# A change to a kernel

A Trainium2 kernel in Tile for eight cores. Each change is traced through the code before it is run; then its result is given, and at the end why.

## The inputs

From the reference program:

~~~python
kernel_name = 'mk_recurrent_d2_jaxref_r8_69b37c'
~~~

The reference program's inputs, by name, type and shape, before any split over the cores:

~~~text
L0_attn_x: bfloat16 [8, 512, 128]
L0_attn_Wq: bfloat16 [128, 128]
L0_attn_bq: bfloat16 [128]
L0_attn_Wk: bfloat16 [128, 128]
L0_attn_bk: bfloat16 [128]
L0_attn_Wv: bfloat16 [128, 128]
L0_attn_bv: bfloat16 [128]
L0_ffn_gate: bfloat16 [128, 8]
L0_ffn_W1: bfloat16 [8, 128, 256]
L0_ffn_b1: bfloat16 [8, 256]
L0_ffn_W2: bfloat16 [8, 256, 128]
L0_ffn_b2: bfloat16 [8, 128]
L1_attn_norm_w: bfloat16 [128]
L1_attn_in_proj_w: bfloat16 [512, 128]
L1_attn_conv_w: bfloat16 [256, 4]
L1_attn_conv_b: bfloat16 [256]
L1_attn_x_proj_w: bfloat16 [40, 256]
L1_attn_dt_proj_w: bfloat16 [256, 8]
L1_attn_dt_proj_b: bfloat16 [256]
L1_attn_A_log: bfloat16 [256, 16]
L1_attn_D: bfloat16 [256]
L1_attn_out_proj_w: bfloat16 [128, 256]
L1_ffn_centroids: bfloat16 [8, 128]
L1_ffn_gamma: bfloat16 [8, 128]
L1_ffn_beta: bfloat16 [8, 128]
L1_ffn_W1: bfloat16 [8, 512, 128]
L1_ffn_b1: bfloat16 [8, 512]
L1_ffn_W2: bfloat16 [8, 128, 512]
L1_ffn_b2: bfloat16 [8, 128]
~~~

## The kernel

This version passes the check below. Parts that the changes do not touch are left out, as marked.

~~~python
import concourse.bass as bass
from concourse import mybir
from concourse.masks import make_identity
from contextlib import ExitStack
F32 = mybir.dt.float32
BF = mybir.dt.bfloat16
HF = mybir.dt.float16
AF = mybir.ActivationFunctionType
OP = mybir.AluOpType
AX = mybir.AxisListType
EPS = 1e-5
NEG = -1.0e30
T, D, TB = 512, 128, 4
E0, H0 = 8, 256
E1, F1 = 8, 512
DI, NS = 256, 16
def input_shard_spec():
    return {"L0_attn_x": (("core_a", "core_b", "hbm"), None, None)}
def kernel(tc, ins, outs):
    nc = tc.nc
    V, S, G, PE, SP = nc.vector, nc.scalar, nc.gpsimd, nc.tensor, nc.sync
    out = outs[0]
    with ExitStack() as ctx:
        cst = ctx.enter_context(tc.tile_pool(name="cst", bufs=1))
        wk = ctx.enter_context(tc.tile_pool(name="wk", bufs=1))
        rot = ctx.enter_context(tc.tile_pool(name="rot", bufs=4))
        pp = ctx.enter_context(tc.tile_pool(name="pp", bufs=1, space=bass.MemoryType.PSUM))
        flip, solo = [0], [False]
        def ps(name, tag=None, shape=(128, 512), dt=F32):
# ... lines 30 to 36 stand in the diff
        def con(shape, dt, name):
            return cst.tile(shape, dt, name=name)
        def mm(o, a, b, start=True, stop=True):
            PE.matmul(o, lhsT=a, rhs=b, start=start, stop=stop, skip_group_check=True)
        ctx.enter_context(tc.manual_schedule())
        S.preload_act_table_set("exp_and_others")
        wrm = con([128, T], BF, "wrm")
        V.memset(wrm[:], 0.0)
        def zpad(n, name, eng=V):
            t = con([128, n], BF, name)
            eng.memset(t[:], 0.0)
            return t
        vecs = zpad(128, "vecs")
        b20 = zpad(128, "b20")
        bvr = zpad(128, "bvr")
        idb = con([128, 128], BF, "idb")
        make_identity(nc, idb[:])
        cgb = zpad(128, "cgb")
        xpn = zpad(DI, "xpn")
        cbr = zpad(DI, "cbr")
        b11 = zpad(F1, "b11")
        b21 = zpad(128, "b21")
        nhalf = con([128, 4], F32, "nhalf")
        V.memset(nhalf[:], -0.5)
        xb = sb([128, TB, D], BF, "xb")
        gateb, wq, wkk, wv = con([128, E0], BF, "gateb"), con([128, 128], BF, "wq"), con([128, 128], BF, "wkk"), con([128, 128], BF, "wv")
        bqc = con([128, 1], BF, "bqc")
        w10 = con([128, E0, H0], BF, "w10")
        w20 = con([128, E0, 2, 128], BF, "w20")
        winp = con([128, 4, 128], BF, "winp")
        cwb = con([128, 2, 4], BF, "cwb")
        wout = con([128, DI], BF, "wout")
        dtp = con([128, 2, 8], BF, "dtp")
# ... lines 70 to 76 stand in the diff
        S.dma_start(out=bqc[:], in_=ins["L0_attn_bq"][:].rearrange("(h o) -> h o", o=1))
        S.dma_start(out=wv[:], in_=ins["L0_attn_Wv"][:, :])
        G.dma_start(out=vecs[0:16, :], in_=ins["L0_ffn_b1"][:, :].rearrange("e (j h) -> (e j) h", h=128))
        G.dma_start(out=vecs[16:17, :], in_=ins["L1_attn_norm_w"][:].rearrange("(o h) -> o h", o=1))
        G.dma_start(out=vecs[17:19, :], in_=ins["L1_attn_dt_proj_b"][:].rearrange("(o h) -> o h", o=2))
        G.dma_start(out=vecs[19:21, :], in_=ins["L1_attn_D"][:].rearrange("(o h) -> o h", o=2))
        for q in range(2):
            SP.dma_start(out=w10[:, q * 4:q * 4 + 4, :], in_=ins["L0_ffn_W1"][q * 4:q * 4 + 4, :, :].rearrange("e d h -> d e h"))
        ones = con([128, T], BF, "ones")
        V.memset(ones[:], 1.0)
        SP.dma_start(out=bvr[0:1, :], in_=ins["L0_attn_bv"][:].rearrange("(o h) -> o h", o=1))
        SP.dma_start(out=cwb[:], in_=ins["L1_attn_conv_w"][:, :].rearrange("(i e) k -> e i k", e=128))
        SP.dma_start(out=cgb[0:8, :], in_=ins["L1_ffn_centroids"][:, :])
        SP.dma_start(out=cgb[8:16, :], in_=ins["L1_ffn_gamma"][:, :])
        SP.dma_start(out=cgb[16:24, :], in_=ins["L1_ffn_beta"][:, :])
        SP.dma_start(out=xpn[0:40, :], in_=ins["L1_attn_x_proj_w"][:, :])
        SP.dma_start(out=winp[:], in_=ins["L1_attn_in_proj_w"][:, :].rearrange("(i e) d -> e i d", e=128))
        SP.dma_start(out=dtp[:], in_=ins["L1_attn_dt_proj_w"][:, :].rearrange("(i e) k -> e i k", e=128))
        SP.dma_start(out=b20[0:8, :], in_=ins["L0_ffn_b2"][:, :])
        for q in range(2):
            SP.dma_start(out=w20[:, q * 4:q * 4 + 4, :, :], in_=ins["L0_ffn_W2"][q * 4:q * 4 + 4, :, :].rearrange("e (j h) d -> h e j d", h=128))
        SP.dma_start(out=wout[:], in_=ins["L1_attn_out_proj_w"][:, :])
        SP.dma_start(out=alog[:], in_=ins["L1_attn_A_log"][:, :].rearrange("(i e) k -> e i k", e=128))
        SP.dma_start(out=cbr[0:1, :], in_=ins["L1_attn_conv_b"][:].rearrange("(o h) -> o h", o=1))
        SP.dma_start(out=b11[0:8, :], in_=ins["L1_ffn_b1"][:, :])
        SP.dma_start(out=b21[0:8, :], in_=ins["L1_ffn_b2"][:, :])
        SP.dma_start_transpose(out=w11t[:], in_=ins["L1_ffn_W1"][:, :, :].rearrange("e f d -> (e f) d"))
        SP.dma_start_transpose(out=w21t[:], in_=ins["L1_ffn_W2"][:, :, :].rearrange("e d f -> (e d) f"))
        idh = con([128, 128], HF, "idh")
        G.tensor_copy(idh[:], idb[:])
        def warm(n, N=512):
            p = ps("pwarm", "acc")
            for _ in range(n):
                mm(p[:, 0:N], wrm[:, 0:128], wrm[:, 0:N])
        warm(5)
# ... lines 112 to 118 left out
        stats(mv0, xb, "l0", range(TB))
        r0 = sb([128, TB], F32, "r0")
        ve0 = sb([128, TB], F32, "ve0")
        V.tensor_scalar(ve0[:], mv0[:, :, 1], EPS, None, op0=OP.add)
        G.tensor_tensor(r0[:], ve0[:], nhalf[:], op=OP.pow)
        negi = con([128, 128], BF, "negi")
        G.tensor_scalar(negi[:], idb[:], NEG, 1.0, op0=OP.mult, op1=OP.mult)
        id2 = con([128, 128, 2], HF, "id2")
        G.tensor_copy(id2[:], idb[:].unsqueeze(2).to_broadcast([128, 128, 2]))
        pxr = ps("pxr")
        for t in range(TB):
            mm(pxr[:, t * 128:(t + 1) * 128], xb[:, t, :], idb[:])
        warm(3, 256)
        xtr = sb([128, T], BF, "xtr")
        S.copy(xtr[:], pxr[:])
        xn = sb([128, TB, D], HF, "xn")
        for t in range(TB):
            V.tensor_scalar(xn[:, t, :], xb[:, t, :], mv0[:, t, 0:1], r0[:, t:t + 1], op0=OP.subtract, op1=OP.mult)
# ... lines 137 to 157 left out
        vcol = con([128, 24], F32, "vcol")
# ... lines 159 to 161 left out
        def b3(a):
            return a.unsqueeze(2).to_broadcast([128, TB, 8])
        def gating():
            lg = sb([128, TB, 8], F32, "lg")
            V.tensor_tensor(lg[:], plg[:, 32:40].unsqueeze(1).to_broadcast([128, TB, 8]), b3(mv0[:, :, 0]), op=OP.mult)
# ... lines 167 to 170 left out
            V.tensor_tensor(dl[:], lg[:], b3(m1[:]), op=OP.subtract)
            V.tensor_tensor(dl[:], dl[:], b3(r0[:]), op=OP.mult)
            ex0 = sb([128, TB, 8], F32, "ex0")
            S.activation(ex0[:], dl[:], AF.Exp)
            eq = sb([128, TB, 8], F32, "eq")
            V.tensor_scalar(eq[:], dl[:], 0.0, NEG, op0=OP.is_ge, op1=OP.mult)
            V.tensor_tensor(eq[:], eq[:], dl[:], op=OP.add)
# ... lines 178 to 180 left out
            V.tensor_tensor(mk[:], dl[:], b3(m2[:]), op=OP.is_ge)
            yield
            V.tensor_tensor(mk[:], mk[:], ex0[:], op=OP.mult)
            ssum = sb([128, TB], F32, "ssum")
            V.tensor_reduce(ssum[:], mk[:], axis=AX.X, op=OP.add)
            zsum = sb([128, TB], F32, "zsum")
            V.tensor_reduce(zsum[:], ex0[:], axis=AX.X, op=OP.add)
            V.scalar_tensor_tensor(ssum[:], zsum[:], 1e-12, ssum[:], op0=OP.mult, op1=OP.max)
            V.reciprocal(ssum[:], ssum[:])
            V.tensor_tensor(wgt[:], mk[:], b3(ssum[:]), op=OP.mult)
            V.tensor_copy(wgp[:, :, 0:8], wgt[:])
            yield
        wgt = sb([128, TB, 8], F32, "wgt")
        wgp = sb([128, TB, 128], HF, "wgp")
        G.memset(wgp[:], 0.0)
        ohp = sb([128, TB, 128], HF, "ohp")
        amp = sb([128, TB, 128], HF, "amp")
        G.memset(ohp[:], 0.0)
        G.memset(amp[:], 0.0)
        cdg = con([128, 2, 4, 128], BF, "cdg")
        cw32 = con([128, 2, 4], F32, "cw32")
        G.tensor_copy(cw32[:], cwb[:])
        for i in range(2):
            for k in range(4):
                G.tensor_scalar(cdg[:, i, k, :], idb[:], cw32[:, i, k:k + 1], 1.0, op0=OP.mult, op1=OP.mult)
        ddg = con([128, 2, 128], HF, "ddg")
        for i in range(2):
            G.tensor_scalar(ddg[:, i, :], idb[:], vcol[:, 19 + i:20 + i], 0.5, op0=OP.mult, op1=OP.mult)
        cvw = con([128, 2, 4, 128], HF, "cvw")
        zw, wot = con([128, 2, 128], HF, "zw"), con([128, 2, 128], HF, "wot")
        xpt = con([128, 2, 128], HF, "xpt")
        dtpt = con([128, DI], BF, "dtpt")
        cgt = con([128, 24], F32, "cgt")
        centh = con([128, 8], BF, "centh")
        wdt = con([128, 2, DI], HF, "wdt")
        dtpp = con([128, 2, 128], BF, "dtpp")
        G.memset(dtpp[:], 0.0)
        G.tensor_copy(dtpp[:, :, 0:8], dtp[:])
        xpz = con([128, DI], BF, "xpz")
        G.memset(xpz[:], 0.0)
        G.tensor_copy(xpz[0:8, :], xpn[0:8, :])
        G.memset(xpt[:], 0.0)
        def prep1():
# ... lines 224 to 230 stand in the diff
                mm(p[:, i * 128:(i + 1) * 128], winp[:, 2 + i, :], idb[:])
                mm(p[:, 256 + i * 128:384 + i * 128], wout[:, i * 128:(i + 1) * 128], idb[:])
            S.mul(zw[:].rearrange("p i d -> p (i d)"), p[:, 0:256], vcol[:, 16:17])
            S.mul(wot[:].rearrange("p i d -> p (i d)"), p[:, 256:512], 0.5)
            p = ps("pxp")
            for i in range(2):
                mm(p[:, i * 128:(i + 1) * 128], xpn[:, i * 128:(i + 1) * 128], idb[:])
                mm(p[:, 256 + i * 128:384 + i * 128], dtpp[:, i, :], idb[:])
            S.copy(dtpt[:], p[:, 256:512])
            S.mul(xpt[:, :, 0:40], p[:, 0:256].rearrange("p (i d) -> p i d", d=128)[:, :, 0:40], 0.5)
        def prep3():
            p = ps("pwd")
            for i in range(2):
                mm(p[:, i * 256:(i + 1) * 256], xpz[:, i * 128:(i + 1) * 128], dtpt[:])
            S.mul(wdt[:].rearrange("p i d -> p (i d)"), p[:], 0.5)
        def prep0():
            p = ps("pcg")
            mm(p[:, 0:128], cgb[:], idb[:])
            V.tensor_copy(cgt[:], p[:, 0:24])
        nega = con([128, 2, NS], F32, "nega")
        a0 = sb([128, E0, 2, T], HF, "a0", "big")
        l1n = [0]
        DV = (6, 8, 9, 11, 12, 14)
        def l1(n, dve=()):
            for _ in range(n):
# ... lines 256 to 258 left out
                p = ps("pu0")
                mm(p[:], w10[:, e, j * 128:(j + 1) * 128], xnt[:])
                bcol = vcol[:, k:k + 1]
                if k in dve:
                    V.tensor_scalar(a0[:, e, j, :], p[:], bcol, 0.0, op0=OP.add, op1=OP.max)
                else:
                    S.activation(a0[:, e, j, :], p[:], AF.Relu, bias=bcol)
        warm(3, 256)
        pg = ps("pg")
        mm(pg[:], mqk[:], xnt[:])
        gT = sb([128, T], HF, "gT")
        S.activation(gT[:], pg[:], AF.Identity, bias=ccol[:])
        gt = gating()
        next(gt)
        l1(2)
        nmx = sb([128, TB], BF, "nmx")
        for lb in range(TB):
            sl = slice(lb * 128, (lb + 1) * 128)
            p = ps("psc")
            mm(p[:], gT[:, sl], xnt[:], True, False)
            mm(p[:, sl], idb[:], negi[:], False, True)
            V.tensor_reduce(nmx[:, lb:lb + 1], p[:], axis=AX.X, op=OP.max, negate=True)
        pvv = ps("pvv")
        for t in range(TB):
            sl = slice(t * 128, (t + 1) * 128)
            mm(pvv[:, sl], xnt[:, sl], wvt[:], True, False)
            mm(pvv[:, sl], ones[:, 0:128], bvr[:], False, True)
        v1 = sb([128, TB, 129], HF, "v1")
        G.memset(v1[:, :, 128:129], 1.0)
        S.copy(v1[:, :, 0:128], pvv[:].rearrange("p (t d) -> p t d", d=128))
        prep0()
        G.tensor_copy(centh[:], cgt[:, 0:8])
        w11g = con([128, E1, F1], HF, "w11g")
        bet8 = con([128, E1, 128], BF, "bet8")
        G.memset(bet8[:], 0.0)
        for e in range(E1):
            G.tensor_copy(bet8[:, e, e:e + 1], cgt[:, 16 + e:17 + e])
        b1f = con([128, F1], HF, "b1f")
        def b1fold():
            p = ps("pb1")
            for e in range(E1):
                mm(p[:], bet8[:, e, :], w11t[:, 0, e * F1:(e + 1) * F1], e == 0, False)
            mm(p[:], idb[:], b11[:], False, True)
            S.copy(b1f[:], p[:])
        for e in range(E1):
# ... lines 304 to 310 stand in the diff
            mm(p[:], xnt[:, sl], gT[:], True, False)
            mm(p[:, sl], idb[:], negi[:], False, False)
            for lb in range(TB):
                mm(p[:, lb * 128:(lb + 1) * 128], nmx[:, lb:lb + 1].to_broadcast([128, 128]), idb[:], False, lb == TB - 1)
            S.activation(pt[:, mb, :], p[:], AF.Exp)
            l1(2, DV)
        l1(3, DV)
        pwt = ps("pwt")
        for t in range(TB):
            mm(pwt[:, t * 128:(t + 1) * 128], wgp[:, t, :], idh[:])
        wgT = sb([128, T], HF, "wgT")
# ... lines 322 to 329 stand in the diff
                    for mb in range(TB):
                        mm(pk[:, q * 129:(q + 1) * 129], pt[:, mb, lb * 128:(lb + 1) * 128], v1[:, mb, :], mb == 0, mb == TB - 1)
                pv3 = pk[:, 0:258].rearrange("p (t d) -> p t d", d=129)
                V.reciprocal(rs[:, 2 * k:2 * k + 2], pv3[:, :, 128])
                for q in range(2):
                    lb = 2 * k + q
                    V.tensor_scalar(att[:, lb, :], pv3[:, q, 0:128], rs[:, lb:lb + 1], 0.5, op0=OP.mult, op1=OP.mult)
        pmoe = ps("pmoe", "acc")
        x1 = sb([128, TB, D], F32, "x1")
        mv1 = sb([128, TB, 2], F32, "mv1")
        va = sb([128, TB], F32, "va")
        rr = sb([128, TB], F32, "rr")
# ... lines 342 to 348 stand in the diff
            while len(pend) > keep:
                t, hf, yw = pend.pop(0)
# ... lines 351 to 357 stand in the diff
                p = ps("py0")
                for e4 in range(4):
                    e = hf * 4 + e4
# ... lines 361 to 366 stand in the diff
                                    wgt[:, t, hf * 4:hf * 4 + 4].unsqueeze(2).to_broadcast([128, 4, 128]), op=OP.mult)
                else:
# ... lines 369 to 379 stand in the diff
            xv = x1[:, ts, :].rearrange("p t d -> p (t d)")
            V.scalar_tensor_tensor(xv, th0[:, cs], 1.0, pmoe[:, cs], op0=OP.add, op1=OP.mult)
            V.tensor_tensor(xv, xv, att[:, ts, :].rearrange("p t d -> p (t d)"), op=OP.mult)
            V.tensor_tensor(xv, xv, xb[:, ts, :].rearrange("p t d -> p (t d)"), op=OP.add)
# ... lines 384 to 681 stand in the diff
~~~

## The check

Each version is built for the chip and then run in the instruction-level simulator with its race detector on. The run must end, and the outputs must be finite and agree with the reference within bounds. A version can fail by a data race, a semaphore race, a deadlock, NaN or inf, wrong values, a read of memory that it has not written, or a refusal by the build. The simulator fills memory that was never written with NaN and refuses most reads of bytes that still belong to an earlier tile. Tile gives a tile its slot at its first write; tiles of one tag take their slots in the order in which the code first writes them, while other ready work may be reordered; a deadlock over slots is found when the kernel is built.

## Change 1, to the kernel above

~~~diff
--- before.py
+++ after.py
@@ -30,7 +30,7 @@
             if tag is None:
                 flip[0] += 1
                 tag = "pa" if solo[0] or flip[0] % 2 else "pb"
-            bufs = {"pa": 3, "pb": 3, "acc": 2}[tag]
+            bufs = {"pa": 3, "pb": 2, "acc": 3}[tag]
             return pp.tile(list(shape), dt, name=name, tag=tag, bufs=bufs)
         def sb(shape, dt, name, tag=None):
             return wk.tile(shape, dt, name=name, tag=tag or name)
@@ -70,7 +70,7 @@
         alog = con([128, 2, NS], BF, "alog")
         w11t = con([128, 1, E1 * F1], BF, "w11t")
         w21t = con([128, 4, E1 * 128], BF, "w21t")
-        SP.dma_start(out=xb[:], in_=ins["L0_attn_x"][0, :, :].rearrange("(p tb) d -> p tb d", tb=TB))
+        SP.dma_start(out=xb[:].rearrange("p (h q) d -> p h (q d)", h=2), in_=ins["L0_attn_x"][0, :, :].rearrange("(h p q) d -> p h (q d)", h=2, q=2))
         S.dma_start(out=gateb[:], in_=ins["L0_ffn_gate"][:, :])
         SP.dma_start(out=wkk[:], in_=ins["L0_attn_Wk"][:, :])
         S.dma_start(out=wq[:], in_=ins["L0_attn_Wq"][:, :])
@@ -224,7 +224,7 @@
             for i in range(2):
                 p = ps("pcw")
                 mm(p[:], winp[:, i, :], cdg[:, i, :, :].rearrange("p k d -> p (k d)"))
-                S.mul(cvw[:, i, :, :].rearrange("p k d -> p (k d)"), p[:], vcol[:, 16:17])
+                V.tensor_scalar(cvw[:, i, :, :].rearrange("p k d -> p (k d)"), p[:], vcol[:, 16:17], None, op0=OP.mult)
         def prep2():
             p = ps("pzw")
             for i in range(2):
@@ -304,7 +304,7 @@
             G.tensor_scalar(w11g[:, e, :], w11t[:, 0, e * F1:(e + 1) * F1], cgt[:, 8 + e:9 + e], 1.0, op0=OP.mult, op1=OP.mult)
         l1(3)
         next(gt)
-        pt = sb([128, TB, T], HF, "pt")
+        pt = sb([128, TB, T], HF, "pt", "pt")
         for mb in range(TB):
             sl = slice(mb * 128, (mb + 1) * 128)
             p = ps("pst")
@@ -322,8 +322,8 @@
         S.copy(wgT[:], pwt[:])
         rs = sb([128, TB], F32, "rs")
         att = sb([128, TB, D], F32, "att")
-        def att_out():
-            for k in range(2):
+        def att_out(k):
+            if True:
                 pk = ps("patt")
                 for q in range(2):
                     lb = 2 * k + q
@@ -342,7 +342,7 @@
         hn = sb([128, TB, D], HF, "hn")
         hnt = sb([128, T + 4], HF, "hnt")
         G.memset(hnt[:, 0:4], 0.0)
-        hnr = hnt[:, 4:T + 4].rearrange("p (c b) -> p b c", b=TB)
+        hnr = hnt[:, 4:T + 4].rearrange("p (h c q) -> p h q c", h=2, q=2)
         th0 = sb([128, T], F32, "th0")
         pend = []
         def acc_flush(keep=0):
@@ -351,7 +351,7 @@
                 sl = slice(t * 128, (t + 1) * 128)
                 for e4 in range(4):
                     mm(pmoe[:, sl], idh[:], yw[:, e4, :], False, hf == 1 and e4 == 3)
-        def moe0_tb(t):
+        def moe0_tb(t, hook=None):
             sl = slice(t * 128, (t + 1) * 128)
             mm(pmoe[:, sl], wgT[:, sl], b20[:], t == 0, False)
             for hf in range(2):
@@ -361,6 +361,8 @@
                     for j in range(2):
                         mm(p[:, e4 * 128:(e4 + 1) * 128], a0[:, e, j, sl], w20[:, e, j, :], j == 0, j == 1)
                 acc_flush(1)
+                if hook is not None and hf == 1:
+                    hook()
                 yw = rot.tile([128, 4, 128], HF, name="yw")
                 if hf == 0:
                     V.tensor_tensor(yw[:], p[:].rearrange("p (e d) -> p e d", d=128),
@@ -369,11 +371,10 @@
                     for e4 in range(4):
                         S.mul(yw[:, e4, :], p[:, e4 * 128:(e4 + 1) * 128], wgt[:, t, 4 + e4:5 + e4])
                 pend.append((t, hf, yw))
+        ve1 = sb([128, TB], F32, "ve1")
+        rho = sb([128, TB], F32, "rho")
+        xn1 = sb([128, TB, D], HF, "xn1")
         def x1_half(k):
-            if k == 0:
-                acc_flush(2)
-            else:
-                acc_flush()
             cs = slice(k * 256, (k + 1) * 256)
             ts = slice(2 * k, 2 * k + 2)
             S.activation(th0[:, cs], pmoe[:, cs], AF.Tanh, scale=0.5)
@@ -384,298 +385,365 @@
             stats(mv1, x1, "l1", [2 * k, 2 * k + 1])
             V.tensor_scalar(va[:, ts], mv1[:, ts, 1], 1.0 + EPS, EPS * EPS, op0=OP.mult, op1=OP.add)
             G.tensor_tensor(rr[:, ts], va[:, ts], nhalf[:, ts], op=OP.pow)
+        def rho_half(k):
+            ts = slice(2 * k, 2 * k + 2)
+            G.tensor_scalar(ve1[:, ts], mv1[:, ts, 1], EPS, 1.0, op0=OP.add, op1=OP.mult)
+            G.tensor_tensor(rho[:, ts], ve1[:, ts], nhalf[:, ts], op=OP.pow)
+            G.tensor_tensor(rho[:, ts], rho[:, ts], va[:, ts], op=OP.mult)
+            G.tensor_tensor(rho[:, ts], rho[:, ts], rr[:, ts], op=OP.mult)
+            for t in (2 * k, 2 * k + 1):
+                G.tensor_scalar(xn1[:, t, :], hn[:, t, :], rho[:, t:t + 1], 1.0, op0=OP.mult, op1=OP.mult)
         def hn_half(k):
             for t in (2 * k, 2 * k + 1):
                 V.tensor_scalar(hn[:, t, :], x1[:, t, :], mv1[:, t, 0:1], rr[:, t:t + 1], op0=OP.subtract, op1=OP.mult)
         pht = [None]
         def ht_half(k):
-            if k == 0:
-                pht[0] = ps("pht")
+            pht[0] = ps("pht")
             for t in (2 * k, 2 * k + 1):
                 mm(pht[0][:, t * 128:(t + 1) * 128], hn[:, t, :], idh[:])
-            S.copy(hnr[:, 2 * k:2 * k + 2, :], pht[0][:, k * 256:(k + 1) * 256].rearrange("p (b c) -> p b c", b=2))
-        moe0_tb(0)
-        att_out()
-        moe0_tb(1)
-        prep1()
-        moe0_tb(2)
-        x1_half(0)
-        moe0_tb(3)
-        hn_half(0)
-        prep2()
-        x1_half(1)
-        ht_half(0)
-        prep3()
-        S.activation(nega[:], alog[:], AF.Exp)
-        V.tensor_scalar(nega[:], nega[:], -1.0, None, op0=OP.mult)
-        b1fold()
-        hn_half(1)
-        warm(6, 256)
-        ht_half(1)
-        xi = sb([128, 2, T], HF, "xi")
-        zs = sb([128, 2, T], HF, "zs")
-        zth, zsb, pz = [], [], []
-        for i in range(2):
+            S.copy(hnr[:, k, :, :], pht[0][:, k * 256:(k + 1) * 256].rearrange("p (b c) -> p b c", b=2))
+        K = 256
+        x1f = x1[:].rearrange("p t d -> p (t d)")
+        xi, zs, dlt, du, dut, bt, crep, pdt, pcb, pzz = {}, {}, {}, {}, {}, {}, {}, {}, {}, {}
+        bd = sb([128, 2, 8, 2, 128, 2], HF, "bd", "big")
+        zth, R = {}, {}
+        def front_a(k):
             p = ps("pz")
-            mm(p[:], zw[:, i, :], hnt[:, 4:T + 4])
-            a = sb([128, T], HF, "zth%d" % i)
-            S.activation(a[:], p[:], AF.Tanh, scale=0.5)
-            zth.append(a)
-            pz.append(p)
-        for i in range(2):
-            p = ps("pxi")
-            for k in range(4):
-                mm(p[:], cvw[:, i, k, :], hnt[:, 1 + k:1 + k + T], k == 0, False)
-            mm(p[:], cbr[:, i * 128:(i + 1) * 128], ones[:], False, True)
-            th = rot.tile([128, T], F32, name="th")
-            S.activation(th[:], p[:], AF.Tanh, scale=0.5)
-            V.scalar_tensor_tensor(xi[:, i, :], th[:], 1.0, p[:], op0=OP.add, op1=OP.mult)
-        S.preload_act_table_set("natural_log_exp_and_others")
-        def zcopy(i):
-            b = sb([128, T], HF, "zsb%d" % i)
-            S.copy(b[:], pz[i][:])
-            zsb.append(b)
-            G.tensor_tensor(zs[:, i, :], zth[i][:], zsb[i][:], op=OP.mult)
-            G.tensor_tensor(zs[:, i, :], zs[:, i, :], zsb[i][:], op=OP.add)
-        zcopy(0)
-        zcopy(1)
-        dlt = sb([128, 2, T], F32, "dlt")
-        du = sb([128, 2, T], HF, "du")
-        dut = sb([128, TB, DI], HF, "dut")
-        pdt = []
-        for i in range(2):
-            p = ps("pdt")
-            for j in range(2):
-                mm(p[:], wdt[:, j, i * 128:(i + 1) * 128], xi[:, j, :], j == 0, j == 1)
-            pdt.append(p)
-        pc = ps("pc")
-        for i in range(2):
-            mm(pc[:], xpt[:, i, :], xi[:, i, :], i == 0, i == 1)
-        pbt = ps("pbt")
-        for t in range(TB):
-            for i in range(2):
-                mm(pbt[:, t * 16:(t + 1) * 16], xi[:, i, t * 128:(t + 1) * 128], xpt[:, i, 8:24], i == 0, i == 1)
-        def softplus(i):
-            cl = rot.tile([128, T], F32, name="cl", tag="th")
-            V.tensor_scalar(cl[:], pdt[i][:], vcol[:, 17 + i:18 + i], 40.0, op0=OP.add, op1=OP.min)
+            for i in range(2):
+                mm(p[:, i * K:(i + 1) * K], zw[:, i, :], hnt[:, 4 + k * K:4 + k * K + K])
+            zth[k] = sb([128, 2 * K], HF, "zth%d" % k)
+            S.activation(zth[k][:], p[:], AF.Tanh, scale=0.5)
+            pzz[k] = p
+            zcopy(k)
+            xi[k] = sb([128, 2, K], HF, "xi%d" % k)
+            for i in range(2):
+                p = ps("pxi")
+                for c in range(4):
+                    mm(p[:, 0:K], cvw[:, i, c, :], hnt[:, 1 + c + k * K:1 + c + k * K + K], c == 0, False)
+                mm(p[:, 0:K], cbr[:, i * 128:(i + 1) * 128], ones[:, 0:K], False, True)
+                th = rot.tile([128, K], F32, name="th")
+                S.activation(th[:], p[:, 0:K], AF.Tanh, scale=0.5)
+                V.scalar_tensor_tensor(xi[k][:, i, :], th[:], 1.0, p[:, 0:K], op0=OP.add, op1=OP.mult)
+        def zcopy(k):
+            zsb = sb([128, 2 * K], HF, "zsb%d" % k)
+            S.copy(zsb[:], pzz[k][:])
+            zs[k] = sb([128, 2 * K], HF, "zs%d" % k)
+            G.tensor_tensor(zs[k][:], zth[k][:], zsb[:], op=OP.mult)
+            G.tensor_tensor(zs[k][:], zs[k][:], zsb[:], op=OP.add)
+        def front_b(k):
+            p = ps("pdt", "acc")
+            for i in range(2):
+                for j in range(2):
+                    mm(p[:, i * K:(i + 1) * K], wdt[:, j, i * 128:(i + 1) * 128], xi[k][:, j, :], j == 0, j == 1)
+            pdt[k] = p
+            p = ps("pcb")
+            for i in range(2):
+                mm(p[:, 0:K], xpt[:, i, :], xi[k][:, i, :], i == 0, i == 1)
+            for b in range(2):
+                for i in range(2):
+                    mm(p[:, K + b * 16:K + b * 16 + 16], xi[k][:, i, b * 128:(b + 1) * 128], xpt[:, i, 8:24], i == 0, i == 1)
+            pcb[k] = p
+            dlt[k] = sb([128, 2, K], F32, "dlt%d" % k)
+            du[k] = sb([128, 2, K], HF, "du%d" % k)
+            dut[k] = sb([128, 2, DI], HF, "dut%d" % k)
+        cls = {}
+        def softplus(k, i):
+            cl = rot.tile([128, K], F32, name="cl")
+            V.tensor_scalar(cl[:], pdt[k][:, i * K:(i + 1) * K], vcol[:, 17 + i:18 + i], 40.0, op0=OP.add, op1=OP.min)
             S.activation(cl[:], cl[:], AF.Exp)
             S.activation(cl[:], cl[:], AF.Ln, bias=1.0)
-            cls[i] = cl
-        cls = {}
-        softplus(0)
-        csb = sb([128, T], HF, "csb")
-        S.copy(csb[0:40, :], pc[0:40, :])
-        cdr = nc.dram_tensor("cdr", [NS, T], HF)
-        SP.dma_start(out=cdr[:, :], in_=csb[24:40, :])
-        crep = sb([128, NS, T], HF, "crep")
-        for q in range(8):
-            SP.dma_start(out=crep[:, q * 2:(q + 1) * 2, :], in_=cdr[q * 2:(q + 1) * 2, :].partition_broadcast(128))
-        bt = sb([128, TB, NS], HF, "bt")
-        V.tensor_copy(bt[:].rearrange("p t s -> p (t s)"), pbt[:, 0:64])
-        ve1 = sb([128, TB], F32, "ve1")
-        rho = sb([128, TB], F32, "rho")
-        G.tensor_scalar(ve1[:], mv1[:, :, 1], EPS, 1.0, op0=OP.add, op1=OP.mult)
-        G.tensor_tensor(rho[:], ve1[:], nhalf[:], op=OP.pow)
-        G.tensor_tensor(rho[:], rho[:], va[:], op=OP.mult)
-        G.tensor_tensor(rho[:], rho[:], rr[:], op=OP.mult)
-        xn1 = sb([128, TB, D], HF, "xn1")
-        for t in range(TB):
-            G.tensor_scalar(xn1[:, t, :], hn[:, t, :], rho[:, t:t + 1], 1.0, op0=OP.mult, op1=OP.mult)
-        bd = sb([128, 8, TB, 128, 2], HF, "bd", "big")
-        def mk_bd(sp):
-            V.tensor_tensor(bd[:, sp, :, :, :], id2[:].unsqueeze(1).to_broadcast([128, TB, 128, 2]),
-                            bt[:, :, 2 * sp:2 * sp + 2].unsqueeze(2).to_broadcast([128, TB, 128, 2]), op=OP.mult)
-        def delta(i):
-            V.scalar_tensor_tensor(dlt[:, i, :], pdt[i][:], vcol[:, 17 + i:18 + i], cls[i][:], op0=OP.add, op1=OP.max)
-            V.scalar_tensor_tensor(du[:, i, :], dlt[:, i, :], 0.5, xi[:, i, :], op0=OP.mult, op1=OP.mult)
-        def dut_t(i):
-            p2 = ps("pdu")
-            for t in range(TB):
-                mm(p2[:, t * 128:(t + 1) * 128], du[:, i, t * 128:(t + 1) * 128], idh[:])
-            S.copy(dut[:, :, i * 128:(i + 1) * 128], p2[:].rearrange("p (t d) -> p t d", d=128))
-        mk_bd(0)
-        delta(0)
-        x1f = x1[:].rearrange("p t d -> p (t d)")
-        M = {}
-        def moe1():
-            softplus(1)
-            yield 300
-            delta(1)
-            yield 300
+            cls[k, i] = cl
+        def bc_out(k):
+            csb = sb([128, K], HF, "csb%d" % k)
+            S.copy(csb[0:40, :], pcb[k][0:40, 0:K])
+            cdr = nc.dram_tensor("cdr%d" % k, [NS, K], HF)
+            SP.dma_start(out=cdr[:, :], in_=csb[24:40, :])
+            crep[k] = sb([128, NS, K], HF, "crep%d" % k)
+            for q in range(4):
+                SP.dma_start(out=crep[k][:, q * 4:(q + 1) * 4, :], in_=cdr[q * 4:(q + 1) * 4, :].partition_broadcast(128))
+        def b_out(k):
+            bt[k] = sb([128, 8, 2, 2], HF, "bt%d" % k)
+            V.tensor_copy(bt[k][:], pcb[k][:, K:K + 32].rearrange("p (b a c) -> p a b c", b=2, c=2))
+        def mk_bd(k, sp, n):
+            V.tensor_tensor(bd[:, k, sp:sp + n, :, :, :].rearrange("p a b m c -> p (a b) m c"),
+                            id2[:].unsqueeze(1).to_broadcast([128, 2 * n, 128, 2]),
+                            bt[k][:, sp:sp + n, :, :].rearrange("p a b c -> p (a b) c").unsqueeze(2).to_broadcast([128, 2 * n, 128, 2]),
+                            op=OP.mult)
+        def delta(k, i):
+            V.scalar_tensor_tensor(dlt[k][:, i, :], pdt[k][:, i * K:(i + 1) * K], vcol[:, 17 + i:18 + i], cls[k, i][:], op0=OP.add, op1=OP.max)
+            V.scalar_tensor_tensor(du[k][:, i, :], dlt[k][:, i, :], 0.5, xi[k][:, i, :], op0=OP.mult, op1=OP.mult)
+        def dut_t(k, i):
+            p = ps("pdu")
+            for b in range(2):
+                mm(p[:, b * 128:(b + 1) * 128], du[k][:, i, b * 128:(b + 1) * 128], idh[:])
+            S.copy(dut[k][:, :, i * 128:(i + 1) * 128], p[:, 0:K].rearrange("p (t d) -> p t d", d=128))
+        def b32(a):
+            return a.unsqueeze(2).to_broadcast([128, 2, 8])
+        def route_a(k):
+            ts = slice(2 * k, 2 * k + 2)
             psc = ps("psc1")
-            for t in range(TB):
-                mm(psc[:, t * 8:t * 8 + 8], hnr[:, t, :], centh[:])
-            sc = psc[:, 0:32].rearrange("p (t e) -> p t e", e=8)
-            mx = sb([128, TB], F32, "mx")
+            for b in range(2):
+                mm(psc[:, b * 8:b * 8 + 8], hnr[:, k, b, :], centh[:])
+            sc = psc[:, 0:16].rearrange("p (t e) -> p t e", e=8)
+            mx = sb([128, 2], F32, "mx%d" % k)
             V.tensor_reduce(mx[:], sc, axis=AX.X, op=OP.max)
-            V.tensor_tensor(ohp[:, :, 0:8], sc, b3(mx[:]), op=OP.is_ge)
-            yield 800
-            dut_t(1)
-            yield 600
+            V.tensor_tensor(ohp[:, ts, 0:8], sc, b32(mx[:]), op=OP.is_ge)
+            R["mx", k] = mx
+        def route_b(k):
             p = ps("poh")
-            for t in range(TB):
-                mm(p[:, t * 128:(t + 1) * 128], ohp[:, t, :], idh[:])
-            oht = sb([128, T], HF, "oht")
-            S.copy(oht[:].rearrange("p (c b) -> p b c", b=TB), p[:].rearrange("p (b c) -> p b c", b=TB))
-            mdr = nc.dram_tensor("mdr", [E1, T], HF)
+            for b in range(2):
+                mm(p[:, b * 128:(b + 1) * 128], ohp[:, 2 * k + b, :], idh[:])
+            oht = sb([128, K], HF, "oht%d" % k)
+            S.copy(oht[:].rearrange("p (c b) -> p b c", b=2), p[:, 0:K].rearrange("p (b c) -> p b c", b=2))
+            mdr = nc.dram_tensor("mdr%d" % k, [E1, K], HF)
             SP.dma_start(out=mdr[:, :], in_=oht[0:8, :])
-            mrep = sb([128, E1, T], HF, "mrep")
-            for q in range(2):
-                SP.dma_start(out=mrep[:, q * 4:q * 4 + 4, :], in_=mdr[q * 4:q * 4 + 4, :].partition_broadcast(128))
-            al = sb([128, TB], F32, "al")
-            V.tensor_tensor(al[:], rho[:], mx[:], op=OP.mult)
+            mrep = sb([128, E1, K], HF, "mrep%d" % k)
+            SP.dma_start(out=mrep[:], in_=mdr[:, :].partition_broadcast(128))
+            R["oht", k], R["mrep", k] = oht, mrep
+        def route_c(k):
+            ts = slice(2 * k, 2 * k + 2)
+            al = sb([128, 2], F32, "al%d" % k)
+            V.tensor_tensor(al[:], rho[:, ts], R["mx", k][:], op=OP.mult)
             V.tensor_scalar(al[:], al[:], -1.0, 80.0, op0=OP.mult, op1=OP.min)
-            yield 600
             S.activation(al[:], al[:], AF.Exp)
-            yield 600
+            R["al", k] = al
+        def route_d(k):
+            ts = slice(2 * k, 2 * k + 2)
+            al = R["al", k]
             V.tensor_scalar(al[:], al[:], 1.0, None, op0=OP.add)
             V.reciprocal(al[:], al[:])
-            am = sb([128, TB, 8], F32, "am")
-            V.tensor_tensor(am[:], ohp[:, :, 0:8], b3(al[:]), op=OP.mult)
-            V.tensor_copy(amp[:, :, 0:8], am[:])
-            yield 600
+            V.tensor_tensor(am[:, ts, :], ohp[:, ts, 0:8], b32(al[:]), op=OP.mult)
+            V.tensor_copy(amp[:, ts, 0:8], am[:, ts, :])
+        def route_e(k):
             p = ps("pam")
-            for t in range(TB):
-                mm(p[:, t * 128:(t + 1) * 128], amp[:, t, :], idh[:])
-            amT = sb([128, T], HF, "amT")
-            S.copy(amT[:], p[:])
-            yield 600
-            xm = sb([128, E1, T], HF, "xm")
-            for e in range(E1):
-                (G if e in (2, 4, 6, 7) else V).tensor_tensor(xm[:, e, :], hnt[:, 4:T + 4], mrep[:, e, :], op=OP.mult)
-                yield 400
-            a1 = sb([128, 4, T], HF, "a1")
-            for f in range(4):
+            for b in range(2):
+                mm(p[:, b * 128:(b + 1) * 128], amp[:, 2 * k + b, :], idh[:])
+            S.copy(amT[:, k * K:(k + 1) * K], p[:, 0:K])
+        am = sb([128, TB, 8], F32, "am")
+        amT = sb([128, T], HF, "amT")
+        c40 = con([128, 1], F32, "c40")
+        G.memset(c40[:], 40.0)
+        def moe1(k):
+            xm = sb([128, E1, K], HF, "xm%d" % k, "xm")
+            hsl = hnt[:, 4 + k * K:4 + k * K + K]
+            for e in range(0, E1, 4):
+                V.tensor_tensor(xm[:, e:e + 4, :], hsl.unsqueeze(1).to_broadcast([128, 4, K]), R["mrep", k][:, e:e + 4, :], op=OP.mult)
+                yield 500
+            a1 = sb([128, 4, K], HF, "a1%d" % k, "a1")
+            for f2 in range(2):
                 p = ps("pu1")
-                for e in range(E1):
-                    mm(p[:], w11g[:, e, f * 128:(f + 1) * 128], xm[:, e, :], e == 0, False)
-                    if e in (2, 5):
-                        yield 650
-                mm(p[:], b1f[:, f * 128:(f + 1) * 128], oht[:], False, True)
-                S.activation(a1[:, f, :], p[:], AF.Relu)
-                yield 650
+                for g in range(2):
+                    f = f2 * 2 + g
+                    o = p[:, g * K:(g + 1) * K]
+                    for e in range(E1):
+                        mm(o, w11g[:, e, f * 128:(f + 1) * 128], xm[:, e, :], e == 0, False)
+                        if e == 4:
+                            yield 650
+                    mm(o, b1f[:, f * 128:(f + 1) * 128], R["oht", k][:], False, True)
+                    if g == 0:
+                        yield 500
+                S.activation(a1[:, f2 * 2:f2 * 2 + 2, :].rearrange("p f c -> p (f c)"), p[:], AF.Relu)
+                yield 500
             acc = ps("pffn", "acc")
-            a1r = a1[:].rearrange("p f (c b) -> p f b c", b=TB)
+            a1r = a1[:].rearrange("p f (c b) -> p f b c", b=2)
             pend = []
             def flush():
                 while pend:
-                    t, hf, yw = pend.pop(0)
-                    sl = slice(t * 128, (t + 1) * 128)
+                    b, hf, yw = pend.pop(0)
                     for e4 in range(4):
-                        mm(acc[:, sl], idh[:], yw[:, e4, :], False, hf == 1 and e4 == 3)
-            for t in range(TB):
-                sl = slice(t * 128, (t + 1) * 128)
-                mm(acc[:, sl], amT[:, sl], b21[:], t == 0, False)
-                mm(acc[:, sl], idh[:], xn1[:, t, :], False, False)
+                        mm(acc[:, b * 128:(b + 1) * 128], idh[:], yw[:, e4, :], False, hf == 1 and e4 == 3)
+            for b in range(2):
+                t = 2 * k + b
+                mm(acc[:, b * 128:(b + 1) * 128], amT[:, t * 128:(t + 1) * 128], b21[:], b == 0, False)
+                mm(acc[:, b * 128:(b + 1) * 128], idh[:], xn1[:, t, :], False, False)
                 for hf in range(2):
                     p = ps("py1")
                     for f in range(4):
-                        mm(p[:], a1r[:, f, t, :], w21t[:, f, hf * 512:(hf + 1) * 512], f == 0, f == 3)
+                        mm(p[:], a1r[:, f, b, :], w21t[:, f, hf * 512:(hf + 1) * 512], f == 0, f == 3)
                         if f == 1:
                             yield 600
                     yw = rot.tile([128, 4, 128], HF, name="yw")
                     for e4 in range(4):
                         S.mul(yw[:, e4, :], p[:, e4 * 128:(e4 + 1) * 128], am[:, t, hf * 4 + e4:hf * 4 + e4 + 1])
                     flush()
-                    pend.append((t, hf, yw))
+                    pend.append((b, hf, yw))
                     yield 800
             flush()
-            yield 600
-            c40 = con([128, 1], F32, "c40")
-            G.memset(c40[:], 40.0)
-            sg = sb([128, T], F32, "sg")
-            S.activation(sg[:], acc[:], AF.Relu, bias=c40[:])
+            yield 300
+            sg = sb([128, K], F32, "sg%d" % k, "sg")
+            S.activation(sg[:], acc[:, 0:K], AF.Relu, bias=c40[:])
             S.activation(sg[:], sg[:], AF.Exp, scale=-1.0, bias=c40[:])
-            yield 600
             S.activation(sg[:], sg[:], AF.Ln, bias=1.0)
             S.activation(sg[:], sg[:], AF.Exp, scale=-1.0)
             yield 600
-            g1 = sb([128, T], F32, "g1")
-            V.tensor_tensor(g1[:], acc[:], sg[:], op=OP.mult)
-            M["g1"] = g1
-            yield 0
-        bg = moe1()
-        solo[0] = True
-        yz = sb([128, 2, T], HF, "yz")
-        DVE_C = (31,)
-        N = 2 * NS
-        pbs, das, hs, hcs = {}, {}, {}, {}
-        py = {}
+            g1 = sb([128, K], F32, "g1%d" % k)
+            V.tensor_tensor(g1[:], acc[:, 0:K], sg[:], op=OP.mult)
+            R["g1", k] = g1
+            yield 100
+        h0 = sb([128, 16, 2, K], HF, "h0")
+        pbs, das, hcs, py = {}, {}, {}, {}
+        NU = 32
+        def uki(u):
+            return u // 16, (u // 8) % 2, u % 8
+        def stage_a(u):
+            k, i, sp = uki(u)
+            da = rot.tile([128, 2, K], F32, name="da", bufs=5)
+            for c in range(2):
+                S.activation(da[:, c, :], dlt[k][:, i, :], AF.Exp, scale=nega[:, i, 2 * sp + c:2 * sp + c + 1])
+            das[u] = da
         def stage_b(u):
-            i, s = divmod(u, NS)
-            da = rot.tile([128, T], F32, name="da", bufs=5)
-            S.activation(da[:], dlt[:, i, :], AF.Exp, scale=nega[:, i, s:s + 1])
-            das[u] = da
-        def stage_pb(u):
-            i, s = divmod(u, NS)
+            k, i, sp = uki(u)
             pb = ps("pb", "pb")
-            for t in range(TB):
-                mm(pb[:, t * 128:(t + 1) * 128], dut[:, t, i * 128:(i + 1) * 128], bd[:, s // 2, t, :, s % 2])
+            for c in range(2):
+                for b in range(2):
+                    mm(pb[:, c * K + b * 128:c * K + (b + 1) * 128], dut[k][:, b, i * 128:(i + 1) * 128], bd[:, k, sp, b, :, c])
             pbs[u] = pb
         def stage_s(u):
-            i, s = divmod(u, NS)
-            h = rot.tile([128, T], HF, name="h", bufs=6)
-            V.tensor_tensor_scan(h[:], das.pop(u)[:], pbs.pop(u)[:], 0.0, op0=OP.mult, op1=OP.add)
-            hc = rot.tile([128, T], HF, name="hc", bufs=9)
-            (V if u in DVE_C else G).tensor_tensor(hc[:], h[:], crep[:, s, :], op=OP.mult)
+            k, i, sp = uki(u)
+            da, pb = das.pop(u), pbs.pop(u)
+            if k == 0:
+                h = h0[:, u, :, :]
+            else:
+                h = rot.tile([128, 2, K], HF, name="h1", bufs=6)[:]
+            for c in range(2):
+                ini = 0.0 if k == 0 else h0[:, u - 16, c, K - 1:K]
+                V.tensor_tensor_scan(h[:, c, :], da[:, c, :], pb[:, c * K:(c + 1) * K], ini, op0=OP.mult, op1=OP.add)
+            hc = rot.tile([128, 2, K], HF, name="hc", bufs=8)
+            G.tensor_tensor(hc[:], h, crep[k][:, 2 * sp:2 * sp + 2, :], op=OP.mult)
             hcs[u] = hc
-        yz_done = {}
         def stage_y(u):
-            i, s = divmod(u, NS)
-            if s == 0:
-                py[i] = ps("py", "acc")
-                mm(py[i][:], ddg[:, i, :], xi[:, i, :], True, False)
-            mm(py[i][:], idh[:], hcs.pop(u)[:], False, s == NS - 1)
-        LAG = 5
-        AHEAD = 3
+            k, i, sp = uki(u)
+            if u % 16 == 0:
+                py[k] = ps("py", "acc")
+                for j in range(2):
+                    mm(py[k][:, j * K:(j + 1) * K], ddg[:, j, :], xi[k][:, j, :], j == 0, False)
+            hc = hcs.pop(u)
+            for c in range(2):
+                mm(py[k][:, i * K:(i + 1) * K], idh[:], hc[:, c, :], False, sp == 7 and c == 1)
+        every, mine = {}, {}
+        for k in range(2):
+            every[k] = sb([128, 8, K], BF, "every%d" % k, "pt" if k else None)
+            mine[k] = sb([128, K], BF, "mine%d" % k)
+        def final(k, cc):
+            yz = sb([128, 2, K], HF, "yz%d" % k)
+            V.tensor_tensor(yz[:].rearrange("p i c -> p (i c)"), py[k][:], zs[k][:], op=OP.mult)
+            po = ps("po", "acc")
+            yzr = yz[:].rearrange("p i (c b) -> p i b c", b=2)
+            for b in range(2):
+                mm(po[:, b * 128:(b + 1) * 128], idh[:], xn1[:, 2 * k + b, :], b == 0, False)
+            for b in range(2):
+                for i in range(2):
+                    mm(po[:, b * 128:(b + 1) * 128], yzr[:, i, b, :], wot[:, i, :], False, i == 1)
+            x2 = sb([128, K], F32, "x2%d" % k, "x2")
+            V.tensor_tensor(x2[:], po[:, 0:K], R["g1", k][:], op=OP.mult)
+            V.tensor_tensor(mine[k][:], x2[:], x1f[:, k * K:(k + 1) * K], op=OP.add)
+            cc.remote_dma_broadcast_einops(every[k][:], mine[k][:], remote_sem=cc.sems[k], repeat="R p f -> S p R f")
+            cc.wait_inc(cc.sems[k], 16, acquire=[every[k][:]])
+            SP.dma_start(out=out[:, k * K:(k + 1) * K, :].rearrange("r (p q) d -> p r (q d)", q=2), in_=every[k][:])
+        prep1()
+        moe0_tb(0)
+        att_out(0)
+        moe0_tb(1)
+        prep2()
+        moe0_tb(2, lambda: x1_half(0))
+        prep3()
+        att_out(1)
+        moe0_tb(3)
+        hn_half(0)
+        ht_half(0)
+        acc_flush()
+        x1_half(1)
+        S.activation(nega[:], alog[:], AF.Exp)
+        V.tensor_scalar(nega[:], nega[:], -1.0, None, op0=OP.mult)
+        solo[0] = True
+        front_a(0)
+        hn_half(1)
+        route_a(0)
+        front_b(0)
+        rho_half(0)
+        b1fold()
+        b_out(0)
+        mk_bd(0, 0, 1)
+        softplus(0, 0)
+        ht_half(1)
+        bc_out(0)
+        route_b(0)
+        delta(0, 0)
+        mk_bd(0, 1, 1)
+        stage_a(0)
+        dut_t(0, 0)
+        rho_half(1)
+        def background():
+            softplus(0, 1)
+            route_a(1)
+            yield 500
+            delta(0, 1)
+            route_c(0)
+            yield 300
+            dut_t(0, 1)
+            S.preload_act_table_set("exp_and_others")
+            front_a(1)
+            S.preload_act_table_set("natural_log_exp_and_others")
+            yield 2000
+            route_d(0)
+            route_e(0)
+            front_b(1)
+            b_out(1)
+            route_b(1)
+            yield 1300
+            bc_out(1)
+            route_c(1)
+            yield 600
+            for i in range(2):
+                softplus(1, i)
+                yield 600
+                delta(1, i)
+                yield 300
+                dut_t(1, i)
+                yield 300
+            route_d(1)
+            yield 300
+            route_e(1)
+            yield 300
+            for c in moe1(0):
+                yield c
+            R["moe", 0] = True
+            yield 0
+            for c in moe1(1):
+                yield c
+            R["moe", 1] = True
+        bg = background()
+        LAG, AHEAD = 4, 2
         stage_b(0)
-        mk_bd(1)
-        dut_first = dut_t(0)
-        for u in range(0, AHEAD):
-            stage_pb(u)
-            if u:
-                stage_b(u)
+        stage_a(1)
+        stage_b(1)
         budget = 0
-        for u in range(N + LAG):
-            if u < N:
-                stage_s(u)
-                if u % 2 == 0 and u // 2 + 2 < 8:
-                    mk_bd(u // 2 + 2)
-            if u + AHEAD < N:
-                stage_b(u + AHEAD)
-                stage_pb(u + AHEAD)
-            if u - LAG >= 0:
-                stage_y(u - LAG)
-                if u - LAG == NS - 1:
-                    V.tensor_tensor(yz[:, 0, :], py[0][:], zs[:, 0, :], op=OP.mult)
-            if u < N:
-                budget += 850
-            while budget > 0:
-                c = next(bg, None)
-                if c is None:
-                    break
-                budget -= c
-        for _ in bg:
-            pass
-        po = ps("po", "acc")
-        yzr = yz[:].rearrange("p i (c b) -> p i b c", b=TB)
-        for t in range(TB):
-            sl = slice(t * 128, (t + 1) * 128)
-            mm(po[:, sl], idh[:], xn1[:, t, :], t == 0, False)
-            mm(po[:, sl], yzr[:, 0, t, :], wot[:, 0, :], False, False)
-        V.tensor_tensor(yz[:, 1, :], py[1][:], zs[:, 1, :], op=OP.mult)
-        for t in range(TB):
-            sl = slice(t * 128, (t + 1) * 128)
-            mm(po[:, sl], yzr[:, 1, t, :], wot[:, 1, :], False, True)
-        x2 = sb([128, T], F32, "x2")
-        mine = sb([128, T], BF, "mine")
-        for k in range(2):
-            cs = slice(k * 256, (k + 1) * 256)
-            V.tensor_tensor(x2[:, cs], po[:, cs], M["g1"][:, cs], op=OP.mult)
-            V.tensor_tensor(mine[:, cs], x2[:, cs], x1f[:, cs], op=OP.add)
-        every = sb([128, 8, T], BF, "every")
-        with tc.collective(replica_groups=[list(range(8))], shared_outs=[every[:]], sems=1) as cc:
-            (recv,) = cc.sems
-            cc.remote_dma_broadcast_einops(every[:], mine[:], remote_sem=recv, repeat="R p f -> S p R f")
-            cc.wait_inc(recv, 16, acquire=[every[:]])
-        SP.dma_start(out=out[:, :, :].rearrange("r (p t) d -> p r (t d)", t=TB), in_=every[:])
+        with tc.collective(replica_groups=[list(range(8))], shared_outs=[every[0][:], every[1][:]], sems=2) as cc:
+            sent = False
+            for u in range(NU + LAG):
+                if u < NU:
+                    stage_s(u)
+                    if u < 6 and u % 2 == 0:
+                        mk_bd(0, u + 2, 2)
+                    if 8 <= u < 16 and u % 2 == 0:
+                        mk_bd(1, u - 8, 2)
+                if u + AHEAD < NU:
+                    stage_a(u + AHEAD)
+                    stage_b(u + AHEAD)
+                if u - LAG >= 0:
+                    stage_y(u - LAG)
+                if u < NU:
+                    budget += 800
+                while budget > 0:
+                    c = next(bg, None)
+                    if c is None:
+                        break
+                    budget -= c
+                if not sent and u - LAG >= 15 and ("moe", 0) in R:
+                    final(0, cc)
+                    sent = True
+            for _ in bg:
+                pass
+            if not sent:
+                final(0, cc)
+            final(1, cc)
~~~

### Trace

1. The diff in order:
 - PSUM tags become pa 3, pb 2, acc 3.
 - The `xb` load maps token = h*256 + 2p + q.
 - `prep1` evacuates on `V`.
 - `pt` takes the explicit tag "pt".
 - `att_out(k)` handles one half.
 - `hnr` becomes (h q c).
 - `moe0_tb` gets a hook, and `x1_half` loses its flushes.
 - Everything after is split into halves of K=256: `front_a/b`, `route_*`, `moe1(k)`, paired scans with state kept in `h0`, and `final(k)` with two `every` tiles and two semaphores.

2. Does the new token order agree from load to store? `xb` column block t=2h+q holds token h*256+2p+q. `hnr[:, k, :, :]` is [128, 2, 128] and puts (q,c) at column 4+256k+2c+q, which is sequence order. The convolution for k=0 reads columns 1+c to 256+c, at most 259, and half 0 fills 4..259. For k=1 it reads 257..515, and `ht_half(1)` stands before `background`. `oht`, `a1r` and `yzr` use (c b) with b=2, the same order. The store takes `out[:, k*K:(k+1)*K, :]` as (p q), giving [128, 8, 256], the shape of `every[k]`. The mapping closes.

3. Does the hook read finished sums? `pend` after tile 1 is [(1,0),(1,1)]. In tile 2, hf=0 pops (1,0). With hf=1, `acc_flush(1)` pops (1,1), leaving [(2,0)], then `hook()` runs. `pmoe[:, 0:256]` is complete for t=0,1, and `att_out(0)` has filled `att` 0:2. After tile 3, `pend` is [(3,0),(3,1)]. The bare `acc_flush()` empties it before `x1_half(1)`, and `att_out(1)` is already issued. Complete at both reads.

4. Does sharing a bank spoil an accumulation? `py[k]` starts with `j == 0`, so one clear of the bank. j=1 lands on clear bits and overwrites, and the rest adds. `po` and `pffn` start only at b==0. `pu1`, `pdt` and `pcb` do restart in one bank, but each earlier group has had its last matmul by then. The Trainium skill's PSUM page says a second `first_mm` harms only a group that still has matmuls to come. No partial sum is lost.

5. Can pb with two slots block? `stage_b(0)` and `stage_b(1)` precede the loop. In trip u, `stage_s(u)` scans pb(u) before `stage_b(u+2)` asks for its slot, so at most u+1 and u+2 are live. Last trip: `stage_b(31)` at u=29, after scan 29. Before `solo`, the printed tiles of pa and pb are each evacuated soon after being filled; `plg` is allocated in left-out lines, so its span is not counted here.

6. Can acc with three slots block? Background budget: trip 0 spends 500+300. Trip 1 runs `front_a(1)` for 2000, trip 3 `front_b(1)`, trip 5 `bc_out(1)`, trip 8 `dut_t(1,1)`, trip 9 `route_e(1)`. The part before `moe1(0)` costs 7700. `moe1(0)` costs 1000+4600 up to `pffn`, so `pffn` comes near u=16, and 12200 in all, ending near 19900/800, about u=24. Live acc tiles: `pdt[0]` ends at trip 0, `pdt[1]` spans 3..8, `py[0]` runs from 4, `pffn` from about 16, `py[1]` from 20. At 20 the three are `py[0]`, `pffn`, `py[1]`. `po` of `final(0)` follows the `g1` read that frees `pffn`. The second `pffn` (25500, about u=31) follows `final(0)`, which releases `py[0]` and `po`. `final(1)` then holds `py[1]`, its `po`, and a `pffn` already read. Never four live.

7. Can pa with three slots block after `solo`? In order: pz, pxi, pxi, psc1, pcb, pb1, pht, poh, pdu. `pcb[0]` lives until `bc_out(0)` copies it, and between come only `pb1` and `pht`, each with its own S copy. `pcb[1]` spans only `poh`. `moe1` holds one tile across yields, and no other pa user runs then, since the stages use pb and `final` uses acc. No wait cycle.

8. Are the half-1 operands issued before their readers? `bt[1]` is written at trip 3 and read by `mk_bd(1,0,2)` at 8. `dlt[1]` and `dut[1]` finish by trip 8, and `stage_a(16)`, `stage_b(16)` come at 14. `crep[1]` is loaded at trip 5 and read at 16. For half 0, i=1, `delta(0,1)` is at trip 0 and `dut_t(0,1)` at 1, against first use at trip 6. `mk_bd` for half 0 gives sp 0,1 beforehand, 2,3 at trip 0, 4,5 at 2, 6,7 at 4, each before `stage_b(u+2)`. All bytes exist under those names.

9. Is the scan carry correct? For u=16..31 the initial value is `h0[:, u-16, c, K-1:K]`, the same (i,sp,c) at the last column of half 0. It is fp16 where the scan once ran unbroken. The Trainium skill's VectorE page allows a [P,1] scalar at its own 2-byte dtype, and one fp16 rounding is small.

10. Does the removed table preload leave `Ln` on the wrong set in `softplus(0, 0)`? The Trainium skill says the compiler back end puts a load before every activation that needs one. That costs time, not values.

11. Is `prep1` legal on `V`? It has one PSUM input, a [P,1] SBUF scalar and a fp16 SBUF output, all allowed. GpSimd's new operations (`rho_half`, `hc`, `zs`) touch SBUF only.

12. May a peer write `every[1]` over live `pt`? Both are 4096 bytes on tag "pt". The last reader of `pt` is `att_out(1)`, issued before `tc.collective(... shared_outs=[every[0][:], every[1][:]])` opens, so the declared output takes the slot after the release. Peers depend on that collective's ready signal. Each half has its own semaphore, waited to 16, and every core sends half 0 before it waits, so no circular wait forms. Later `SP` work is only the stores.

13. Space: `h0` adds 16384 bytes. `xm`, `a1`, `every`, `hc`, `sg` and `x2` give back 4096+2048+4096+1024+2048 = 13312. Net growth is about 3 KiB, small.

14. Nothing printed fails. The riskiest new access is the remote write into `every[1]` over `pt`, closed by its place in `shared_outs` after the last `pt` read; after it comes the acc rotation, closed by the `g1` read. The forecast is a pass, with doubt left for the builder's treatment of sends and waits inside a long collective block.

Verdict before the run: it passes the check (chance of passing: 77 in 100).

### Result

The version passed the check.

## Why change 1 passed

A near version deadlocked:

~~~text
concourse.bass_interp.DeadlockException: Deadlock detected!
Tile pb1_760 (needed by I-761, InstMatmult from kernel.py::40) is waiting for a slot of tag 'pb' of pool 'pp' (bufs=2); all of that tag's slots are held by pdt_739, pz_707.
If the tiles on a line above must be live at the same time, raise bufs= for their tag or give some of them another tag.
Core 0, ins I-762, InstMatmult from kernel.py::40 deadlocked waiting for instruction I-761, InstMatmult from kernel.py::40 to start in instruction I-762
Core 0, ins I-763, InstMatmult from kernel.py::40 deadlocked waiting for instruction I-762, InstMatmult from kernel.py::40 to start in instruction I-763
[cut]
~~~

From that version to this one:

~~~diff
--- before.py
+++ after.py
@@ -415,4 +415,5 @@
             S.activation(zth[k][:], p[:], AF.Tanh, scale=0.5)
             pzz[k] = p
+            zcopy(k)
             xi[k] = sb([128, 2, K], HF, "xi%d" % k)
             for i in range(2):
@@ -431,5 +432,5 @@
             G.tensor_tensor(zs[k][:], zs[k][:], zsb[:], op=OP.add)
         def front_b(k):
-            p = ps("pdt")
+            p = ps("pdt", "acc")
             for i in range(2):
                 for j in range(2):
@@ -626,9 +627,9 @@
         def final(k, cc):
             yz = sb([128, 2, K], HF, "yz%d" % k)
+            V.tensor_tensor(yz[:].rearrange("p i c -> p (i c)"), py[k][:], zs[k][:], op=OP.mult)
             po = ps("po", "acc")
             yzr = yz[:].rearrange("p i (c b) -> p i b c", b=2)
             for b in range(2):
                 mm(po[:, b * 128:(b + 1) * 128], idh[:], xn1[:, 2 * k + b, :], b == 0, False)
-            V.tensor_tensor(yz[:].rearrange("p i c -> p (i c)"), py[k][:], zs[k][:], op=OP.mult)
             for b in range(2):
                 for i in range(2):
@@ -655,4 +656,5 @@
         S.activation(nega[:], alog[:], AF.Exp)
         V.tensor_scalar(nega[:], nega[:], -1.0, None, op0=OP.mult)
+        solo[0] = True
         front_a(0)
         hn_half(1)
@@ -671,7 +673,5 @@
         stage_a(0)
         dut_t(0, 0)
-        zcopy(0)
         rho_half(1)
-        solo[0] = True
         def background():
             softplus(0, 1)
@@ -685,5 +685,4 @@
             front_a(1)
             S.preload_act_table_set("natural_log_exp_and_others")
-            zcopy(1)
             yield 2000
             route_d(0)
~~~

The likeliest break was PSUM slot rotation around `b1fold()`. `pb` now has `bufs=2`, and in the near version `b1fold()` asks for a `pb` tile while two long-lived tiles hold both slots.

In the near version `pz` was read again by `zcopy(0)`, issued only after `dut_t(0, 0)`. `pdt` was read last by `delta(0, 1)` in `background`. With `solo[0]` still false at `b1fold()`, all three drew from `pb`. The message names it: `pb1_760` waits while `pdt_739` and `pz_707` hold both slots. The `S.copy` of `zcopy(0)` stands behind `S` copies of matmuls such as `pht`, and those stand behind `pb1` on the tensor engine, so `pz` could not come free. `delta(0, 1)` needs the `S` activations of `softplus(0, 1)`, which stand later still in the `S` order, so `pdt` could not either. The message shows later matmuls held behind I-761.

Here `zcopy(k)` sits inside `front_a`, so the last read of `pz` is issued before the matmuls of the `pxi` tiles and well before `b1fold()`. `p = ps("pdt", "acc")` takes `pdt` out of the rotation. `solo[0] = True` before `front_a(0)` sends untagged tiles to `pa` with three slots and leaves `pb` to `stage_b`.

The deciding rule, from the message and Tile: a tile whose tag has every slot held gets one only when a holder is released, and a holder whose last reader is queued behind the waiter cannot be released first; where that is true of every holder, the build deadlocks. Which of the edits would suffice alone is not run.

On a chip. No chip run of this version is shown, and a pass in the simulator leaves that open.

The trace in hindsight. The forecast was right. Steps 5 to 7 decided it. Recounted: 7700 budget units before `moe1(0)`, 12200 inside it, so `pffn` opens at u=16, `final(0)` comes at u=24 and the second `pffn` at u=31; at most three `acc` tiles live. Step 7 lists `pz` but does not name the line that frees it, `zcopy(k)` inside `front_a`, nor the place of `solo[0] = True`; those, with `pdt` on `acc`, are what the near version lacked. Step 14 ranked `every[1]` over `pt` first instead. Step 5 left `plg` uncounted because its lines are left out. The pass settles, in the simulator, that doubt and the one about sends inside a long collective block.

To carry over. When a change lowers a PSUM tag's `bufs` or stretches a tile's life across other allocations, list for each tile its last reader and check that, where a tile finds every slot of its tag held, the last reader of at least one holder is not queued behind it.
